# A change to a kernel

A Trainium2 kernel in raw Bass. Each change is traced through the code before it is run; then its result is given, and at the end why.

## The inputs

From the reference program:

~~~python
kernel_name = 'mk_macaron_d2_jaxref_r8_87f0fd'
~~~

The reference program's inputs, by name, type and shape:

~~~text
L0_attn_x: float32 [8, 256, 128]
L0_attn_ocr_context: float32 [4, 256, 128]
L0_attn_Wq: float32 [128, 128]
L0_attn_bq: float32 [128]
L0_attn_Wk: float32 [128, 128]
L0_attn_bk: float32 [128]
L0_attn_Wv: float32 [128, 128]
L0_attn_bv: float32 [128]
L0_attn_Wo: float32 [128, 128]
L0_attn_bo: float32 [128]
L0_attn_ocr_bias: float32 [128]
L0_ffn_Win: float32 [128, 64]
L0_ffn_bin_: float32 [64]
L0_ffn_W1: float32 [64, 16]
L0_ffn_b1: float32 [64, 16]
L0_ffn_W2: float32 [64, 16]
L0_ffn_b2: float32 [64]
L0_ffn_Wout: float32 [64, 128]
L0_ffn_bout: float32 [128]
L1_attn_W_dq: float32 [64, 128]
L1_attn_W_uq: float32 [128, 64]
L1_attn_W_dkv: float32 [64, 128]
L1_attn_W_uk: float32 [128, 64]
L1_attn_W_uv: float32 [128, 64]
L1_attn_W_o: float32 [128, 128]
L1_ffn_w_gate: float32 [352, 128]
L1_ffn_w_up: float32 [352, 128]
L1_ffn_w_down: float32 [128, 352]
~~~

## The kernel

This version passes the check below. Parts that the changes do not touch are left out, as marked.

~~~python
import numpy as np
import concourse.bass as bass
from concourse import mybir
from contextlib import ExitStack
B, S, D = 8, 256, 128
P = 128
H, HD = 16, 8
NT = B * S // P
M, INNER = 64, 16
KVL, QL = 64, 64
FI = 352
BLK = 16
NPART = 3
NQK = NPART * NPART * HD
NST = NQK + NPART
EPS = 1e-5
BAND = 2
BAND_UNIT = 10.0
QSCALE = BAND_UNIT / HD ** 0.5
HH = H // 2
HA = 9
HP = 11
NEG = -1e30
ROUND = 1.5 * 2.0 ** 22
EXP_BITS = 0x7F800000
TIE_DOWN = 1.0 - 2.0 ** -22
PACKED = [("bin2", 1), ("w1", INNER), ("b1", INNER), ("w2", INNER), ("b2", 1), ("win", M), ("wout", D), ("bout", D),
# ... lines 28 to 30 left out
PK_FFN = sum(w for _, w in PACKED[:8])
def build(nc, A, out_d):
    f32, bf16, i32 = mybir.dt.float32, mybir.dt.bfloat16, mybir.dt.int32
    ALU, ACT, AX = mybir.AluOpType, mybir.ActivationFunctionType, mybir.AxisListType
    ctx = ExitStack()
    sems = {}
    def sem(name):
        if name not in sems:
            sems[name] = ctx.enter_context(nc.semaphore(name))
        return sems[name]
    with ctx:
        def sb(name, shape, dt=f32):
            return ctx.enter_context(nc.sbuf_tensor(name, shape, dt))
        psum = ctx.enter_context(nc.psum_tensor("psum", [P, 8, 512], f32))
# ... lines 45 to 55 left out
        def packed(tensor, layout, name):
            lo = sum(w for _, w in layout[:[k for k, _ in layout].index(name)])
            return tensor[:, lo:lo + dict(layout)[name]]
# ... lines 59 to 80 left out
        def two(name, shape, dt=f32):
            return [sb(f"{name}{i}", shape, dt) for i in range(2)]
        stat = two("stat", [P, 4, 6])
        mv = two("mv", [P, 4, 2])
        carrier = sb("carrier", [P, 1])
        veps = two("veps", [P, 4])
        rstd = two("rstd", [P, 4])
        xn = two("xn", [P, 4, D])
        xT = two("xT", [D, 512])
        s_sb = two("s_sb", [P, 256])
        h_sb = two("h_sb", [P, INNER, 256])
        g_sb = two("g_sb", [P, 256])
        hv = two("hv", [P, 256])
        hsum = two("hsum", [P, 256])
        qk_f = [two("q_f", [D, 2, S]), two("k_f", [D, 2, S])]
        qk_r = [sb("q_r", [D, 2, S]), sb("k_r", [D, 2, S])]
        parts = [[sb(f"{t}_parts{i}", [D, 2, NPART, S], bf16) for i in range(4)] for t in "qk"]
        q_dram = nc.dram_tensor("q_dram", (2, B, NPART, NPART, HD, H, S), bf16).ap()
        k_dram = nc.dram_tensor("k_dram", (2, B, NPART, HD, H, S), bf16).ap()
        v_all = sb("v_all", [P, NT, H, HD])
        v_b = two("v_b", [P, 2, H, 32])
        qst = [sb(f"qst{i}", [NST, HH, S], bf16) for i in range(4)]
        kst = [sb(f"kst{i}", [NST, HH, S], bf16) for i in range(4)]
        nm3 = two("nm3", [P, HH, 3])
        nm = two("nm", [P, HH, 2])
        nmr = sb("nmr", [P, HH * 2])
        nmb = sb("nmb", [P, NPART, HH * 2], bf16)
        nmp = two("nmp", [P, NPART, 32])
        nmT = two("nmT", [NPART * 32, P], bf16)
        pexp = [h_sb[0][:, 4 * i:4 * i + 4].rearrange("p (e a) c -> p e (a c)", e=2) for i in range(4)]
        ou = two("ou", [P, 2, 2, P])
        rsum = sb("rsum", [P, 2, HH, 1])
        o_sb = two("o_sb", [P, 2, H, HD])
        oT = sb("oT", [D, 2, P])
        def quant_buffers(tag, width):
            return {k: sb(f"{tag}_{k}", [P, width]) for k in "vptq"} | \
                   {k: sb(f"{tag}_{k}", [P, width // BLK]) for k in ("am", "sc0", "sc1", "rr", "rs")}
        hbuf = quant_buffers("hb", 2 * FI)
        xbuf = quant_buffers("xb", 2 * D)
        fx_q = two("fx_q", [P, 2 * D])
        band_f = xbuf["v"][:, 0:P + 2 * BAND]
        mask_f, mask_f2 = (xbuf["t"][:, i * P:(i + 1) * P] for i in range(2))
        fxT = two("fxT", [D, 2 * P])
        sg = sb("sg", [P, 2, FI])
        hh = sb("hh", [P, 2, FI])
        hq = two("hq", [P, 2, FI])
        hT = [parts[i][3][:].rearrange("p e k t -> p (e k t)").bitcast(f32).rearrange("p (c t) -> p c t", c=3) for i in range(2)]
        block = ctx.enter_context(nc.Block())
        def wait(eng, name, value):
            if isinstance(value, int) and value <= 0:
                return
            eng.wait_ge(sem(name), value)
        def step(eng, which, ph, k):
            for name, v in ph["entry"].get((which, k), []):
                eng.wait_ge(sem(name), v)
            if which in ph:
                ph[which](eng, k + ph["first"], k % 2, lambda lag: 0 <= k - lag < ph["n"])
        def loop(eng, which, ph, lo, hi):
            if which in ph:
                with eng.Fori(lo // 2, hi // 2) as i:
                    ph[which](eng, 2 * i + ph["first"], 0, lambda lag: True)
                    ph[which](eng, 2 * i + (ph["first"] + 1), 1, lambda lag: True)
        def tiles(lo, n):
            return x[:, bass.ds(lo, n)]
        def ln_stats(dve, nu, par, lo, nt, ready):
            wait(dve, *ready)
            wait(dve, "ln_xn", nu)
            for t in range(nt):
                last = nc.vector.bn_stats(stat[par][:, t], x[:, bass.ds(lo + t, 1)].rearrange("p a d -> p (a d)"))
            last.then_inc(sem("ln_stat"), 1)
            dve.wait_ge(sem("ln_stat"), nu + 1)
            nc.vector.memset(carrier[:], 0.0)
            for t in range(nt):
                last = nc.vector.bn_aggr(mv[par][:, t], stat[par][:, t])
            last.then_inc(sem("ln_mv"), 1)
            dve.wait_ge(sem("ln_mv"), nu + 1)
            nc.vector.tensor_scalar(veps[par][:, 0:nt], mv[par][:, 0:nt, 1], EPS, None, ALU.add).then_inc(sem("ln_veps"), 1)
        def ln_norm(dve, nu, par, lo, nt, readers):
            dve.wait_ge(sem("ln_rstd"), nu + 1)
            for name, v in readers:
                wait(dve, name, v)
            for t in range(nt):
                last = nc.vector.tensor_scalar(xn[par][:, t], x[:, bass.ds(lo + t, 1)].rearrange("p a d -> p (a d)"),
                                               mv[par][:, t, 0:1], rstd[par][:, t:t + 1], ALU.subtract, ALU.mult)
            last.then_inc(sem("ln_xn"), 1)
        def ln_pool(pool, nu, par, nt):
            pool.wait_ge(sem("ln_veps"), nu + 1)
            nc.gpsimd.tensor_tensor(rstd[par][:, 0:nt], veps[par][:, 0:nt], mhalf[:, 0:nt], ALU.pow).then_inc(sem("ln_rstd"), 1)
        def xT_pe(pe, nu, tu, par):
            pe.wait_ge(sem("ln_xn"), nu + 1)
            wait(pe, "xT_copied", tu)
            for t in range(4):
                last = nc.tensor.transpose(bank[0][:, t * P:(t + 1) * P], xn[par][:, t], ident[:])
            last.then_inc(sem("xT_ps"), 1)
        def xT_act(act, tu, par, reader, count):
            act.wait_ge(sem("xT_ps"), tu + 1)
            wait(act, reader, count)
            nc.scalar.activation(xT[par][:], bank[0], ACT.Copy).then_inc(sem("xT_copied"), 1)
        def bias_pool(pool, lo, nt, bias, ready, value, done):
            pool.wait_ge(sem(ready), value)
            nc.gpsimd.tensor_tensor(tiles(lo, nt), tiles(lo, nt), bias[:].unsqueeze(1).to_broadcast([P, nt, D]), ALU.add).then_inc(sem(done), 1)
        G_FIRST = 3
        def ffn_phase(inst, nu0, tu0, x_ready, entry, quantise={}):
            f0 = 4 * inst
            def pe_s(pe, u, par):
                pe.wait_ge(sem("xT_copied"), u + (tu0 - f0) + 1)
                wait(pe, "f_s", u)
                nc.tensor.matmul(bank[1][0:M, 0:256], win[:], xT[par][:, 0:256], start=True, stop=True)
                nc.tensor.matmul(bank[1][M:P, 0:256], win[:], xT[par][:, 256:512], start=True, stop=True).then_inc(sem("f_sps"), 1)
            def pe_g(pe, u, par, js):
                if js[0] == 0:
                    wait(pe, "f_g", u - 1)
                for j in js:
                    if j < HA:
                        pe.wait_ge(sem("f_ha"), u * HA + (j + 1))
                    elif j < HP:
                        pe.wait_ge(sem("f_hd"), u * (HP - HA) + (j - HA + 1))
                    else:
                        pe.wait_ge(sem("f_sum"), (u + 1) * (INNER - HP))
                    last = nc.tensor.matmul(bank[2 + par][:, 0:256], dw2[:, j] if j < HP else ident[:],
                                            h_sb[par][:, j] if j < HP else hsum[par][:], start=(j == 0), stop=(j == HP))
                if js[-1] == HP:
                    last.then_inc(sem("f_gps"), 1)
            def pe_out(pe, u, par):
                pe.wait_ge(sem("f_g"), u + 1)
                wait(pe, "f_x", u - 1)
                for t in range(4):
                    r = slice(M * (t // 2), M * (t // 2) + M)
                    last = nc.tensor.matmul(bank[4 + 2 * par + t // 2][:, (t % 2) * P:(t % 2) * P + P], g_sb[par][r, (t % 2) * P:(t % 2) * P + P],
                                            wout[r, :], start=True, stop=True)
                last.then_inc(sem("f_ops"), 1)
            def pe_body(pe, k, par, there):
                if there(0):
                    xT_pe(pe, k + (nu0 - f0), k + (tu0 - f0), par)
                if there(2):
                    pe_out(pe, k - 2, par)
                if there(1):
                    pe_g(pe, k - 1, 1 - par, range(0, G_FIRST))
                if there(0):
                    pe_s(pe, k, par)
                if there(1):
                    pe_g(pe, k - 1, 1 - par, range(G_FIRST, HP + 1))
            def act_body(act, k, par, there):
                if there(0):
                    u = k
                    xT_act(act, u + (tu0 - f0), par, "f_sps", u - 1)
                    act.wait_ge(sem("f_sps"), u + 1)
                    wait(act, "f_gps", u - 1)
                    wait(act, "f_hv", (u - 1) * (INNER - HP))
                    nc.scalar.activation(s_sb[par][:], bank[1][:, 0:256], ACT.Identity, bias=bin2[:, 0:1]).then_inc(sem("f_s"), 1)
                    act.wait_ge(sem("f_s"), u + 1)
                    for j in range(HA):
                        nc.scalar.activation(h_sb[par][:, j], s_sb[par][:], ACT.Relu, bias=b1[:, j:j + 1], scale=w1[:, j:j + 1]).then_inc(sem("f_ha"), 1)
                if there(1):
                    u = k - 1
                    act.wait_ge(sem("f_gps"), u + 1)
                    wait(act, "f_ops", u - 1)
                    nc.scalar.activation(g_sb[1 - par][:], bank[3 - par][:, 0:256], ACT.Copy).then_inc(sem("f_g"), 1)
            def dve_hidden(dve, u, par):
                ns = INNER - HP
                dve.wait_ge(sem("f_s"), u + 1)
                wait(dve, "f_gps", u - 1)
                def hidden(out, j):
                    return nc.vector.tensor_scalar(out, s_sb[par][:], w1[:, j:j + 1], nb1[:, j:j + 1], ALU.mult, ALU.max)
                for i in range(ns):
                    j = HP + i
                    wait(dve, "f_sum", u * ns + max(i - 1, 0))
                    hidden(hv[i % 2][:], j).then_inc(sem("f_hv"), 1)
                    if i < HP - HA:
                        hidden(h_sb[par][:, HA + i], HA + i).then_inc(sem("f_hd"), 1)
                    if u in quantise:
                        for n in range(2 * i, min(2 * i + 2, STEPS)):
                            weight_step(dve, quantise[u], n)
                    dve.wait_ge(sem("f_hv"), u * ns + (i + 1))
                    if i == 0:
                        ins = nc.vector.tensor_scalar(hsum[par][:], hv[i % 2][:], w2[:, j:j + 1], b2e[:, 0:1], ALU.mult, ALU.add)
                    else:
                        dve.wait_ge(sem("f_sum"), u * ns + i)
                        ins = nc.vector.scalar_tensor_tensor(hsum[par][:], hv[i % 2][:], w2[:, j:j + 1], hsum[par][:], ALU.mult, ALU.add)
                    ins.then_inc(sem("f_sum"), 1)
            def dve_body(dve, k, par, there):
                if there(0):
                    nu = k + (nu0 - f0)
                    ln_stats(dve, nu, par, 4 * (k - f0), 4, x_ready(k - f0))
                if there(0):
                    ln_norm(dve, nu, par, 4 * (k - f0), 4, [("xT_ps", k + (tu0 - f0) - 1)])
                if there(1):
                    dve_hidden(dve, k - 1, 1 - par)
                if there(2):
                    u = k - 2
                    dve.wait_ge(sem("f_ops"), u + 1)
                    dve.wait_ge(sem("f_xb"), u + 1)
                    xs = tiles(4 * (u - f0), 4).rearrange("p (a t) d -> p a (t d)", a=2)
                    nc.vector.scalar_tensor_tensor(xs, psum[:, 4 + 2 * par:6 + 2 * par, 0:2 * P], 0.5, xs, ALU.mult, ALU.add).then_inc(sem("f_x"), 1)
            def pool_body(pool, k, par, there):
                if there(0):
                    ln_pool(pool, k + (nu0 - f0), par, 4)
                if there(1) and k - 1 in quantise:
                    weight_pool(pool, quantise[k - 1])
                if there(0):
                    bias_pool(pool, 4 * (k - f0), 4, hbout, "ln_xn", k + (nu0 - f0) + 1, "f_xb")
            return dict(pe=pe_body, act=act_body, dve=dve_body, pool=pool_body, first=f0, n=4, entry=entry)
        NSAVE = 16 * 2 * (NPART + 1)
        def proj_phase(inst, nu0, tu0, x_ready, entry, prepare):
            p0, l0 = 4 * inst, inst == 0
            wq, wk, wv = (wqT, wkT, wvT) if l0 else (wq1, wk1, wv1)
            def pe_qkv(pe, u, par):
                pe.wait_ge(sem("xT_copied"), u + (tu0 - p0) + 1)
                wait(pe, "p_qf", u - 1)
                nc.tensor.matmul(bank[2 + par], wq[:], xT[par][:], start=True, stop=True).then_inc(sem("p_qps"), 1)
                wait(pe, "p_kf", u - 1)
                nc.tensor.matmul(bank[4 + par], wk[:], xT[par][:], start=True, stop=True).then_inc(sem("p_kps"), 1)
                wait(pe, "p_v", u)
                for t in range(4):
                    last = nc.tensor.matmul(bank[1][:, t * P:(t + 1) * P], xT[par][:, t * P:(t + 1) * P], wv[:], start=True, stop=True)
                last.then_inc(sem("p_vps"), 1)
            def act_first(act, u, par, which, tag):
                act.wait_ge(sem(f"p_{tag}ps"), u + 1)
                wait(act, f"p_{tag}parts", u - 1)
                if not l0:
                    act.wait_ge(sem(f"p_dram{u % 4}"), NSAVE)
                ps = bank[(4 if which else 2) + par]
                if not l0:
                    how = dict(func=ACT.Copy)
                elif which == 0:
                    how = dict(func=ACT.Identity, bias=bqs[:, 0:1], scale=QSCALE)
                else:
                    how = dict(func=ACT.Identity, bias=bk[:, 0:1])
                nc.scalar.activation(qk_f[which][par][:], ps.rearrange("p (e t) -> p e t", e=2), **how)
                nc.scalar.activation(parts[which][u % 4][:, :, 0], ps.rearrange("p (e t) -> p e t", e=2), **how).then_inc(sem(f"p_{tag}f"), 1)
            def act_second(act, u, par, which, tag):
                act.wait_ge(sem(f"p_{tag}r"), u + 1)
                nc.scalar.activation(parts[which][u % 4][:, :, 1], qk_r[which][:], ACT.Copy).then_inc(sem(f"p_{tag}2"), 1)
            def split_first(eng, ops, u, par, which, tag):
                eng.wait_ge(sem(f"p_{tag}f"), u + 1)
                wait(eng, f"p_{tag}parts", u)
                ops.tensor_tensor(qk_r[which][:], qk_f[which][par][:], parts[which][u % 4][:, :, 0], ALU.subtract).then_inc(sem(f"p_{tag}r"), 1)
            def split_second(eng, ops, u, par, which, tag):
                eng.wait_ge(sem(f"p_{tag}2"), u + 1)
                ops.tensor_tensor(parts[which][u % 4][:, :, 2], qk_r[which][:], parts[which][u % 4][:, :, 1], ALU.subtract).then_inc(sem(f"p_{tag}parts"), 1)
            def sp_save(sp, u, par):
                sp.wait_ge(sem("p_qparts"), u + 1)
                sp.wait_ge(sem("p_kparts"), u + 1)
                for e in range(2):
                    el = bass.ds(2 * (u - p0) + e, 1)
                    for j in range(NPART):
                        sp.dma_start(q_dram[inst, el, :, j].rearrange("a i d h t -> (a d h) i t"), parts[0][u % 4][:, e]).then_inc(sem(f"p_dram{u % 4}"), 16)
                    sp.dma_start(k_dram[inst, el].rearrange("a j d h t -> (a d h) j t"), parts[1][u % 4][:, e]).then_inc(sem(f"p_dram{u % 4}"), 16)
            def dve_v(dve, u, par):
                dve.wait_ge(sem("p_vps"), u + 1)
                for t in range(4):
                    dst = v_all[:, bass.ds(4 * (u - p0) + t, 1)].rearrange("p a h d -> p (a h) d")
                    src = bank[1][:, t * P:(t + 1) * P].rearrange("p (h d) -> p h d", h=H)
                    if l0:
                        last = nc.vector.tensor_tensor(dst, src, bv[:].rearrange("p (h d) -> p h d", h=H), ALU.add)
                    else:
                        last = nc.vector.tensor_copy(dst, src)
                last.then_inc(sem("p_v"), 1)
            def pe_body(pe, k, par, there):
                if there(1):
                    pe_qkv(pe, k - 1, 1 - par)
                if there(0):
                    xT_pe(pe, k + (nu0 - p0), k + (tu0 - p0), par)
                for n in prepare.get(k - p0, []):
                    pe_prepare(pe, n)
            def act_body(act, k, par, there):
                if there(1):
                    act_first(act, k - 1, 1 - par, 0, "q")
                    act_first(act, k - 1, 1 - par, 1, "k")
                if there(0):
                    xT_act(act, k + (tu0 - p0), par, "p_vps", k - 1)
                for n in prepare.get(k - p0, []):
                    act_prepared(act, n)
                if there(1):
                    act_second(act, k - 1, 1 - par, 0, "q")
                    act_second(act, k - 1, 1 - par, 1, "k")
            def dve_body(dve, k, par, there):
                if there(0):
                    ln_stats(dve, k + (nu0 - p0), par, 4 * (k - p0), 4, x_ready(k - p0))
                if there(2):
                    split_second(dve, nc.vector, k - 2, par, 1, "k")
                if there(0):
                    ln_norm(dve, k + (nu0 - p0), par, 4 * (k - p0), 4, [("xT_ps", k + (tu0 - p0) - 1)])
                if there(1):
                    split_first(dve, nc.vector, k - 1, 1 - par, 1, "k")
                    dve_v(dve, k - 1, 1 - par)
            def pool_body(pool, k, par, there):
                if there(2):
                    split_second(pool, nc.gpsimd, k - 2, par, 0, "q")
                if there(0):
                    ln_pool(pool, k + (nu0 - p0), par, 4)
                if there(1):
                    split_first(pool, nc.gpsimd, k - 1, 1 - par, 0, "q")
                if l0 and there(0):
                    bias_pool(pool, 4 * (k - p0), 4, bo, "ln_xn", k + (nu0 - p0) + 1, "p_xb")
            def sp_body(sp, k, par, there):
                if there(2):
                    sp_save(sp, k - 2, par)
            return dict(pe=pe_body, act=act_body, dve=dve_body, pool=pool_body, sp=sp_body, first=p0, n=4, entry=entry)
        PR = HH // 2
        NSTACK = 16 * (1 + NPART)
        NROW = 16 * NPART
        def attn_phase(inst):
            l0 = inst == 0
            q0 = 4 * inst
            b0 = 8 * inst
            def heads(slot):
                return HH * (slot % 2)
            def sp_stack(sp, qd, slot):
                bpar = slot // 2
                el = bass.ds(2 * (qd - q0) + bpar, 1)
                wait(sp, "a_pv", PR * 4 * qd + PR * (slot - 3))
                hs = slice(heads(slot), heads(slot) + HH)
                sp.dma_start(qst[slot][0:NQK], q_dram[inst, el, :, :, :, hs].rearrange("a i j d h t -> (a i j d) h t")).then_inc(sem(f"a_stack{slot}"), 16)
                for i in range(NPART):
                    r = slice(i * NPART * HD, (i + 1) * NPART * HD)
                    sp.dma_start(kst[slot][r], k_dram[inst, el, :, :, hs].rearrange("a j d h t -> (a j d) h t")).then_inc(sem(f"a_stack{slot}"), 16)
            def pool_vb(pool, qd, bpar):
                wait(pool, "a_pv", PR * 4 * qd + PR * (2 * bpar - 2))
                nc.gpsimd.tensor_copy(v_b[bpar][:, :, :, 0:HD], v_all[:, bass.ds(4 * (qd - q0) + 2 * bpar, 2)]).then_inc(sem("a_vb"), 1)
            def sp_rows(sp, qd, slot):
                sp.wait_ge(sem("a_nTc"), 4 * qd + (slot + 1))
                for i in range(NPART):
                    sp.dma_start(qst[slot][NQK + i:NQK + i + 1].rearrange("o h (t q) -> o h t q", q=P),
                                 nmT[slot % 2][32 * i:32 * i + 2 * HH, :]).then_inc(sem(f"a_row{slot}"), 16)
            def pe_scores(pe, qd, slot, p):
                if p == 0:
                    pe.wait_ge(sem(f"a_stack{slot}"), NSTACK * (qd + 1))
                for e in range(2):
                    h = 2 * p + e
                    wait(pe, "a_max", HH * 4 * qd + (HH * slot + h - 1))
                    ps = bank[e]
                    q, k = qst[slot][0:NQK, h], kst[slot][0:NQK, h]
                    if l0:
                        nc.tensor.matmul(ps[:, 0:S], q[:, 0:P], k[:, 0:S], start=True, stop=True)
                        last = nc.tensor.matmul(ps[:, S:2 * S], q[:, P:S], k[:, 0:S], start=True, stop=True)
                    else:
                        nc.tensor.matmul(ps[:, 0:P], q[:, 0:P], k[:, 0:P], start=True, stop=False)
                        nc.tensor.matmul(ps[:, 0:P], identb[:], maskqk[:], start=False, stop=True)
                        nc.tensor.matmul(ps[:, P:2 * P], q[:, P:S], k[:, 0:P], start=True, stop=True)
                        nc.tensor.matmul(ps[:, 2 * P:3 * P], q[:, P:S], k[:, P:S], start=True, stop=False)
                        last = nc.tensor.matmul(ps[:, 2 * P:3 * P], identb[:], maskqk[:], start=False, stop=True)
                    last.then_inc(sem("a_s"), 1)
            def pe_shifted(pe, qd, slot, p):
                if p == 0:
                    pe.wait_ge(sem(f"a_row{slot}"), NROW * (qd + 1))
                wait(pe, "a_exp", PR * 4 * qd + (PR * slot + p - 1))
                for e in range(2):
                    h = 2 * p + e
                    ps = bank[4 + 2 * (p % 2) + e]
                    q, k = qst[slot][:, h], kst[slot][:, h]
                    if l0:
                        nc.tensor.matmul(ps[:, 0:P + BAND], k[:, 0:P], q[:, 0:P + BAND], start=True, stop=False)
                        nc.tensor.matmul(ps[:, 0:P + BAND], identb[:], bandm[:], start=False, stop=True)
                        nc.tensor.matmul(ps[:, P + BAND:S], k[:, 0:P], q[:, P + BAND:S], start=True, stop=True)
# ... lines 436 to 461 left out
            def pe_ouT(pe, qd, slot):
                pe.wait_ge(sem("a_ou"), 4 * qd + (slot + 1))
                wait(pe, "a_o", 4 * qd + slot)
                if l0:
                    wait(pe, "a_y", 2 * qd + slot // 2)
                for g in range(2):
                    for qt in range(2):
                        last = nc.tensor.transpose(bank[3][:, (2 * qt + g) * P:(2 * qt + g + 1) * P], ou[slot % 2][:, g, qt], ident[:])
                last.then_inc(sem("a_ouT"), 1)
            def pe_maxT(pe, qd, slot):
                pe.wait_ge(sem("a_nmp"), 4 * qd + (slot + 1))
                wait(pe, "a_nTc", 4 * qd + slot)
                wait(pe, "a_o", 4 * qd + (slot - 2))
                if l0 and slot % 2 == 0:
                    wait(pe, "a_y", 2 * qd + (slot // 2) - 1)
                nc.tensor.transpose(bank[3][0:NPART * 32, 0:P], nmp[slot % 2][:].rearrange("p i r -> p (i r)"), ident[:]).then_inc(sem("a_nT"), 1)
            def pe_oT(pe, qd, bpar):
                pe.wait_ge(sem("a_o"), 4 * qd + (2 * bpar + 2))
                for qt in range(2):
                    last = nc.tensor.transpose(bank[3][:, qt * P:(qt + 1) * P], o_sb[bpar][:, qt].rearrange("p h d -> p (h d)"), ident[:])
                last.then_inc(sem("a_oT"), 1)
            def pe_y(pe, qd, bpar):
                pe.wait_ge(sem("a_oTc"), 2 * qd + (bpar + 1))
                for qt in range(2):
                    last = nc.tensor.matmul(bank[3][:, qt * P:(qt + 1) * P], oT[:, qt], woT[:], start=True, stop=True)
                last.then_inc(sem("a_yps"), 1)
            def act_exp(act, qd, slot, p):
                act.wait_ge(sem("a_t"), PR * 4 * qd + (PR * slot + p + 1))
                wait(act, "a_pv", PR * 4 * qd + (PR * (slot - 1) + p + 1))
                w = 2 * S if l0 else S + P
                scale = 1.0 / BAND_UNIT if l0 else 1.0 / HD ** 0.5
                nc.scalar.activation(pexp[p][:, :, 0:w], psum[:, 4 + 2 * (p % 2):6 + 2 * (p % 2), 0:w], ACT.Exp, scale=scale).then_inc(sem("a_exp"), 1)
            def act_maxT(act, qd, slot):
                act.wait_ge(sem("a_nT"), 4 * qd + (slot + 1))
                wait(act, f"a_row{(slot - 2) % 4}", NROW * (qd + (1 if slot >= 2 else 0)))
                nc.scalar.activation(nmT[slot % 2][:], bank[3][0:NPART * 32, 0:P], ACT.Copy).then_inc(sem("a_nTc"), 1)
            def act_ou(act, qd, slot):
                act.wait_ge(sem("a_pv"), PR * 4 * qd + PR * (slot + 1))
                wait(act, "a_ouT", 4 * qd + (slot - 1))
                nc.scalar.activation(ou[slot % 2][:].rearrange("p g t q -> p (g t q)"), bank[2], ACT.Copy).then_inc(sem("a_ou"), 1)
            def act_oT(act, qd, bpar):
                act.wait_ge(sem("a_oT"), 2 * qd + (bpar + 1))
                wait(act, "a_yps", 2 * qd + bpar)
                nc.scalar.activation(oT[:].rearrange("d t q -> d (t q)"), bank[3][:, 0:2 * P], ACT.Copy).then_inc(sem("a_oTc"), 1)
            def dve_max(dve, qd, slot, p):
                for e in range(2):
                    h = 2 * p + e
                    dve.wait_ge(sem("a_s"), HH * 4 * qd + (HH * slot + h + 1))
                    if l0:
                        nc.vector.tensor_reduce(nm[slot % 2][:, h], bank[e].rearrange("p (t k) -> p t k", t=2), AX.X, ALU.max,
                                                negate=True).then_inc(sem("a_max"), 1)
                    else:
                        nc.vector.tensor_reduce(nm3[slot % 2][:, h], bank[e][:, 0:3 * P].rearrange("p (t k) -> p t k", t=3), AX.X, ALU.max,
                                                negate=True).then_inc(sem("a_max"), 1)
            def dve_split(dve, qd, slot):
                u = 4 * qd + slot
                dve.wait_ge(sem("a_max"), HH * 4 * qd + HH * (slot + 1))
                if not l0:
                    nc.vector.tensor_copy(nm[slot % 2][:, :, 0], nm3[slot % 2][:, :, 0])
                    nc.vector.tensor_tensor(nm[slot % 2][:, :, 1], nm3[slot % 2][:, :, 1], nm3[slot % 2][:, :, 2], ALU.min).then_inc(sem("a_nm"), 1)
# ... lines 522 to 547 left out
            def dve_y(dve, qd, bpar):
                dve.wait_ge(sem("a_yps"), 2 * qd + (bpar + 1))
                xs = tiles(4 * (qd - q0) + 2 * bpar, 2)
                nc.vector.tensor_tensor(xs, bank[3][:, 0:2 * P].rearrange("p (t d) -> p t d", t=2), xs, ALU.add).then_inc(sem("a_y"), 1)
            def pool_x(pool, qd, bpar):
                pool.wait_ge(sem("a_o"), 4 * qd + (2 * bpar + 2))
                xs = tiles(4 * (qd - q0) + 2 * bpar, 2)
                nc.gpsimd.tensor_tensor(xs, xs, o_sb[bpar][:].rearrange("p t h d -> p t (h d)"), ALU.add).then_inc(sem("a_x"), 1)
            def neighbour(qd, slot, by):
                return (qd + (slot + by) // 4, (slot + by) % 4)
            def unit(eng, which, qd, slot, has_prev, has_1, has_2, has_3):
                prev, n1, n2, n3 = (neighbour(qd, slot, k) for k in (-1, 1, 2, 3))
                done = has_prev and slot % 2 == 0
                db = (prev[0], prev[1] // 2)
                if which == "sp":
# ... lines 563 to 567 left out
                if which == "pool":
                    if slot % 2 == 0:
                        if has_2:
                            pool_vb(eng, n2[0], n2[1] // 2)
                        if done and not l0:
                            pool_x(eng, *db)
                    return
                for p in range(PR):
                    if which == "pe":
# ... lines 577 to 581 left out
                        elif has_prev:
                            pe_values(eng, *prev, PR - 1)
                        if p == 0 and has_1:
                            pe_maxT(eng, *n1)
                        if p == 1 and has_prev:
                            if has_1:
                                eng.wait_ge(sem("a_nTc"), 4 * n1[0] + (n1[1] + 1))
                            pe_ouT(eng, *prev)
                        if p == 2 and done and l0:
                            pe_oT(eng, *db)
                        if p == 3 and done and l0:
                            pe_y(eng, *db)
                    if which == "act":
                        act_exp(eng, qd, slot, p)
                        if p == 0 and has_prev:
                            act_ou(eng, *prev)
                        if p == 0 and has_1:
                            act_maxT(eng, *n1)
                        if p == 2 and done and l0:
                            act_oT(eng, *db)
                    if which == "dve":
                        if has_2:
                            dve_max(eng, *n2, p)
                        if p == 1 and has_prev:
                            dve_norm(eng, *prev)
                if which == "dve":
                    if has_2:
                        dve_split(eng, *n2)
                    if done and l0:
                        dve_y(eng, *db)
            last = (q0 + 3, 3)
            def saved(sp, c):
                sp.wait_ge(sem(f"p_dram{c}"), NSAVE * (inst + 1))
            def prefetch(eng, which):
                if which == "sp":
                    saved(eng, 0)
                    for slot in range(3):
                        sp_stack(eng, q0, slot)
            def front(eng, which):
                for name, v in {"pe": [("p_v", 4 * inst + 4), ("p_qf", 4 * inst + 4), ("p_kf", 4 * inst + 4)],
                                "pool": [("p_v", 4 * inst + 4)]}.get(which, []):
                    eng.wait_ge(sem(name), v)
                for slot in range(2):
                    if which == "pe":
                        for p in range(PR):
                            pe_scores(eng, q0, slot, p)
                            if slot == 1 and p == 1:
                                pe_maxT(eng, q0, 0)
                    if which == "dve":
# ... lines 631 to 639 left out
            def quad(eng, which, n, beside):
                if which == "sp" and n < 2:
                    for c in ((1,), (2, 3))[n]:
                        saved(eng, c)
# ... lines 644 to 673 left out
        STEPS = 8
        def quant_step(dve, n, src, width, bf, tag, count, par):
            nb = width // BLK
            def blocks(t):
                return t.rearrange("p (b k) -> p b k", k=BLK)
# ... lines 679 to 701 left out
        def quant_v_pool(pool, src, width, bf, tag, count):
            nb = width // BLK
            pool.wait_ge(sem(f"{tag}3"), count)
            nc.gpsimd.tensor_tensor(bf["v"][:, 0:width].rearrange("p (b k) -> p b k", k=BLK), src.rearrange("p (b k) -> p b k", k=BLK),
                                    bf["rs"][:, 0:nb].unsqueeze(2).to_broadcast([P, nb, BLK]), ALU.mult).then_inc(sem(f"{tag}4"), 1)
        def quant_pool(pool, dst, width, bf, tag, count, par, readers):
            nb = width // BLK
            p, t, q = (bf[k][:, 0:width] for k in "ptq")
            pool.wait_ge(sem(f"{tag}7"), count)
            nc.gpsimd.tensor_tensor(q, t, p, ALU.subtract).then_inc(sem(f"{tag}8"), 1)
            pool.wait_ge(sem(f"{tag}8"), count)
            for name, v in readers:
                wait(pool, name, v)
            nc.gpsimd.tensor_tensor(dst.rearrange("p (b k) -> p b k", k=BLK), q.rearrange("p (b k) -> p b k", k=BLK),
                                    bf[f"sc{par}"][:, 0:nb].unsqueeze(2).to_broadcast([P, nb, BLK]), ALU.mult).then_inc(sem(f"{tag}s"), 1)
        KB = (P, P, FI - 2 * P)
        def fp4_phase(inst, nu0, x_ready, entry):
            d0 = 8 * inst
            def pe_f(pe, u, par):
                pe.wait_ge(sem("xqs"), u + 1)
# ... lines 722 to 731 left out
            def pe_o(pe, u, par):
# ... lines 733 to 737 left out
                last.then_inc(sem("d_hTps"), 1)
                pe.wait_ge(sem("d_hT"), u + 1)
                pe.wait_ge(sem("d_x"), u + 1)
                for t in range(2):
# ... lines 742 to 745 left out
            def act_f(act, u, par):
                act.wait_ge(sem("d_xTps"), u + 1)
                wait(act, "d_ups", 2 * u - 2)
                nc.scalar.activation(fxT[par][:], bank[0][:, 0:2 * P], ACT.Copy).then_inc(sem("d_xT"), 1)
                for t in range(2):
                    act.wait_ge(sem("d_gps"), 2 * u + (t + 1))
                    wait(act, "d_h", 2 * u + t - 1)
                    nc.scalar.activation(sg[:, t], bank[1 + t][:, 0:FI], ACT.Silu).then_inc(sem("d_sg"), 1)
            def act_o(act, u, par):
                act.wait_ge(sem("d_hTps"), u + 1)
                nc.scalar.activation(hT[par][:, 0:2].rearrange("p c t -> p (c t)"), bank[5], ACT.Copy)
                nc.scalar.activation(hT[par][0:KB[2], 2], bank[6][0:KB[2], 0:2 * P], ACT.Copy).then_inc(sem("d_hT"), 1)
            def dve_body(dve, k, par, there):
                nu = k + (nu0 - d0)
                if there(3):
                    u = k - 3
                    wait(dve, "hq4", u + NW)
                    for t in range(2):
                        dve.wait_ge(sem("d_sg"), 2 * u + (t + 1))
                        dve.wait_ge(sem("d_ups"), 2 * u + (t + 1))
                        nc.vector.tensor_tensor(hh[:, t], bank[3 + t][:, 0:FI], sg[:, t], ALU.mult).then_inc(sem("d_h"), 1)
                if there(1):
                    ln_norm(dve, nu - 1, 1 - par, 2 * (k - d0) - 2, 2, [])
                    dve.wait_ge(sem("ln_xn"), nu)
                if there(3):
                    dve.wait_ge(sem("d_h"), 2 * (k - 3) + 2)
                def quantise(n):
                    if there(1):
                        quant_step(dve, n, xn[1 - par][:, 0:2].rearrange("p t d -> p (t d)"), 2 * D, xbuf, "xq", k, 1 - par)
                    if there(3):
                        quant_step(dve, n, hh[:].rearrange("p t n -> p (t n)"), 2 * FI, hbuf, "hq", k - 3 + NW + 1, 1 - par)
                for n in range(STEPS // 2):
                    quantise(n)
                if there(0):
                    ln_stats(dve, nu, par, 2 * (k - d0), 2, x_ready(k - d0))
                for n in range(STEPS // 2, STEPS):
                    quantise(n)
                if there(4):
                    u = k - 4
                    dve.wait_ge(sem("d_ops"), u + 1)
                    nc.vector.scalar_tensor_tensor(tiles(2 * (u - d0), 2), bank[7][:, 0:2 * P].rearrange("p (t d) -> p t d", t=2), 0.5,
                                                   tiles(2 * (u - d0), 2), ALU.mult, ALU.add).then_inc(sem("d_x"), 1)
            def pool_body(pool, k, par, there):
                if there(1):
                    quant_v_pool(pool, xn[1 - par][:, 0:2].rearrange("p t d -> p (t d)"), 2 * D, xbuf, "xq", k)
                if there(3):
                    quant_v_pool(pool, hh[:].rearrange("p t n -> p (t n)"), 2 * FI, hbuf, "hq", k - 3 + NW + 1)
                if there(0):
                    ln_pool(pool, k + (nu0 - d0), par, 2)
                if there(1):
                    quant_pool(pool, fx_q[1 - par][:], 2 * D, xbuf, "xq", k, 1 - par, [("d_xTps", k - 2)])
                if there(3):
                    quant_pool(pool, hq[1 - par][:].rearrange("p t n -> p (t n)"), 2 * FI, hbuf, "hq", k - 3 + NW + 1, 1 - par, [])
            def pe_body(pe, k, par, there):
                if there(2):
                    pe_f(pe, k - 2, par)
                if there(4):
                    pe_o(pe, k - 4, par)
            def act_body(act, k, par, there):
                if there(2):
                    act_f(act, k - 2, par)
                if there(4):
                    act_o(act, k - 4, par)
            return dict(pe=pe_body, act=act_body, dve=dve_body, pool=pool_body, first=d0, n=8, entry=entry)
        NW = 3
        def by_width(t):
            return t[:].rearrange("j (h d) -> j d h", d=HD)
# ... lines 813 to 818 left out
        def pe_prepare(pe, n):
            if n >= len(products):
                return pe_transpose(pe, n)
            dst, lhsT, rhs, needs = products[n]
            wait(pe, "c_pc", max(needs, n - 1))
            nc.tensor.matmul(bank[6 + n % 2][0:dst.shape[0], 0:D], lhsT, rhs, start=True, stop=True).then_inc(sem("c_pe"), 1)
        def act_prepared(act, n):
            act.wait_ge(sem("c_pe"), n + 1)
            if n >= len(products):
                return act_transposed(act, n)
            dst = products[n][0]
            nc.scalar.activation(dst[:], bank[6 + n % 2][0:dst.shape[0], 0:D], ACT.Copy).then_inc(sem("c_pc"), 1)
        weights = ((wgn[:].rearrange("p c k -> p (c k)"), 3 * D), (wun[:].rearrange("p c k -> p (c k)"), 3 * D), (wdn[:], FI))
        def weight_step(dve, c, n):
            src, width = weights[c]
            if n == 0:
                dve.wait_ge(sem("in_w"), NLOAD)
            quant_step(dve, n, src, width, hbuf, "hq", c + 1, (c + 1) % 2)
        def weight_pool(pool, c):
            src, width = weights[c]
            quant_v_pool(pool, src, width, hbuf, "hq", c + 1)
            quant_pool(pool, src, width, hbuf, "hq", c + 1, (c + 1) % 2, [])
# ... lines 841 to 851 left out
        def act_transposed(act, n):
            c = n - len(products)
            ps = bank[6 + n % 2]
            if c < 2:
                nc.scalar.activation((wgT, wuT)[c][:], ps[:, 0:FI], ACT.Copy).then_inc(sem("c_pc"), 1)
            else:
                nc.scalar.activation(wdT[:, 0:2].rearrange("p c d -> p (c d)"), ps[:, 0:2 * D], ACT.Copy)
                nc.scalar.activation(wdT[0:KB[2], 2], ps[0:KB[2], 2 * D:3 * D], ACT.Copy).then_inc(sem("c_pc"), 1)
        def ffn_constants(eng, which):
            if which == "dve":
                v = nc.vector
                eng.wait_ge(sem("in_f"), 16)
                eng.wait_ge(sem("c_id"), 1)
                v.tensor_scalar(nb1[:], b1[:], -1.0, None, ALU.mult).then_inc(sem("d_x"), 1)
                v.tensor_tensor(w2b1[:], w2[:], b1[:], ALU.mult).then_inc(sem("c_v"), 1)
                for j in range(HP):
                    v.tensor_scalar(dw2[:, j], ident[:], w2[:, j:j + 1], None, ALU.mult)
                eng.wait_ge(sem("c_v"), 1)
                v.tensor_reduce(b2s[:], w2b1[:, HA:INNER], AX.X, ALU.add).then_inc(sem("c_v"), 1)
                eng.wait_ge(sem("c_v"), 2)
                v.tensor_tensor(b2e[:], b2[:], b2s[:], ALU.add).then_inc(sem("c_small"), 1)
            if which == "dve" or which == "pe":
                eng.wait_ge(sem("c_small"), 1)
        def constants(eng, which, stage):
            g = nc.gpsimd
            if which != "pool":
                return
            for i in ((2,), (), (), (3,))[stage]:
                g.memset(kst[i][:], 1.0).then_inc(sem("c_const"), 1)
            if stage == 1:
                g.memset(mask_f[:], 0.0).then_inc(sem("c_m"), 1)
                g.memset(band_f[:], 1.0).then_inc(sem("c_b"), 1)
                eng.wait_ge(sem("c_m"), 1)
                g.affine_select(out=mask_f2[:], in_=mask_f[:], compare_op=ALU.is_ge, fill=NEG, base=0,
                                pattern=[[1, P]], channel_multiplier=-1).then_inc(sem("c_m"), 1)
                eng.wait_ge(sem("c_m"), 2)
                g.affine_select(out=mask_f[:], in_=mask_f[:], compare_op=ALU.is_ge, fill=NEG, base=0,
                                pattern=[[-1, P]], channel_multiplier=1).then_inc(sem("c_m"), 1)
                eng.wait_ge(sem("c_b"), 1)
                g.affine_select(out=band_f[:], in_=band_f[:], compare_op=ALU.is_ge, fill=0.0, base=0,
                                pattern=[[1, P + 2 * BAND]], channel_multiplier=-1).then_inc(sem("c_b"), 1)
                eng.wait_ge(sem("c_b"), 2)
                g.affine_select(out=band_f[:], in_=band_f[:], compare_op=ALU.is_ge, fill=0.0, base=2 * BAND,
                                pattern=[[-1, P + 2 * BAND]], channel_multiplier=1).then_inc(sem("c_b"), 1)
            if stage == 2:
                for i in range(2):
                    g.memset(v_b[i][:, :, :, HD:HD + 1], 1.0)
                    g.memset(v_b[i][:, :, :, HD + 1:], 0.0)
                    g.memset(nmp[i][:], 0.0)
        def biases(eng, which):
            if which != "sp":
                eng.wait_ge(sem("in_w"), NLOAD)
            if which == "dve":
                eng.wait_ge(sem("c_b"), 3)
                eng.wait_ge(sem("c_m"), 3)
                nc.vector.tensor_copy(identb[:], ident[:])
                nc.vector.tensor_copy(maskqk[:], mask_f[:])
                nc.vector.tensor_copy(maskkq[:], mask_f2[:])
                nc.vector.tensor_copy(bandm[:], band_f[:, BAND:P + 2 * BAND])
                nc.vector.tensor_copy(bandm2[:], band_f[:, 0:P + BAND]).then_inc(sem("c_masks"), 1)
                nc.vector.tensor_tensor(bqs[:], bq[:], ocr[:], ALU.add).then_inc(sem("c_q"), 1)
                eng.wait_ge(sem("c_q"), 1)
                nc.vector.tensor_scalar(bqs[:], bqs[:], QSCALE, None, ALU.mult).then_inc(sem("c_q"), 1)
            if which == "act":
                eng.wait_ge(sem("c_q"), 2)
            if which == "pe":
                eng.wait_ge(sem("c_masks"), 1)
        def early(t, n):
            return isinstance(t, int) and t < n
        ffn_a = ffn_phase(0, 0, 0, lambda t: (f"in_x{t}", 16), {}, {1: 0, 2: 1, 3: 2})
        proj_a = proj_phase(0, 4, 4, lambda t: ("f_x", t + 1),
                            {("pe", 1): [("f_x", 3)],
                             ("pe", 2): [("f_x", 4)]},
                            {2: (0, 1, 2), 3: (3, 4, 5), 4: (6, 7, 8)})
        attn_a = attn_phase(0)
        ffn_b = ffn_phase(1, 8, 8, lambda t: ("a_y", 2 * (t + 1)),
                          {("pe", 0): [("a_max", HH * 16)],
                           ("pe", 1): [("a_y", 8), ("a_exp", PR * 16)]})
        fp4_a = fp4_phase(0, 12, lambda t: ("f_x", 5) if early(t, 2) else ("f_x", 8),
                          {("pe", 2): [("f_x", 8),
                                       ("c_pc", len(products) + 3)],
                           ("act", 3): [("p_dram3", NSAVE)]})
        proj_b = proj_phase(1, 20, 12, lambda t: ("d_x", 1 + 2 * (t + 1)),
                            {("pe", 1): [("d_sg", 16), ("d_h", 16)],
                             ("pe", 2): [("d_hT", 8)]}, {})
        attn_b = attn_phase(1)
        fp4_b = fp4_phase(1, 24, lambda t: ("a_x", t + 1) if early(t, 2) else ("a_x", 8),
                          {("pe", 2): [("a_max", HH * 32), ("a_o", 32)],
                           ("act", 3): [("p_dram3", 2 * NSAVE)]})
        def program(eng, which):
            def run(ph, lo, hi):
                for k in range(lo, hi):
                    step(eng, which, ph, k)
            def both(ph, lo, hi, then, last=()):
                for k in range(lo, hi):
                    if which == "dve" and k in last:
                        step(eng, which, then, k - lo)
                        step(eng, which, ph, k)
                    else:
                        step(eng, which, ph, k)
                        step(eng, which, then, k - lo)
            def next_ffn(slot):
                if slot == 3 and which in ("dve", "pool"):
                    step(eng, which, ffn_b, 0)
            def next_fp4(slot):
                if slot >= 2:
                    step(eng, which, fp4_b, slot - 2)
            def attention(at, beside):
                at["front"](eng, which)
                for n in (0, 1, 3):
                    at["quad"](eng, which, n, beside)
                at["back"](eng, which)
            for k in range(4):
                step(eng, which, ffn_a, k)
                if k == 0:
                    ffn_constants(eng, which)
                constants(eng, which, k)
            if which == "sp":
                eng.wait_ge(sem("c_const"), 4)
            biases(eng, which)
            both(ffn_a, 4, 6, proj_a, (5,))
            run(proj_a, 2, 4)
            attn_a["prefetch"](eng, which)
            run(proj_a, 4, 6)
            attention(attn_a, next_ffn)
            if which in ("pe", "act"):
                step(eng, which, ffn_b, 0)
            run(ffn_b, 1, 3)
            both(ffn_b, 3, 6, fp4_a)
            run(fp4_a, 3, 4)
            loop(eng, which, fp4_a, 4, 8)
            run(fp4_a, 8, 9)
            both(fp4_a, 9, 12, proj_b, (11,))
            run(proj_b, 3, 4)
            attn_b["prefetch"](eng, which)
            run(proj_b, 4, 6)
            attention(attn_b, next_fp4)
            run(fp4_b, 2, 4)
            loop(eng, which, fp4_b, 4, 8)
            run(fp4_b, 8, 12)
        @block.sync
        def _(sp):
            xv = A["L0_attn_x"].rearrange("b (t p) d -> p (b t) d", p=P)
            sp.dma_start(x[:, 0:4], xv[:, 0:4]).then_inc(sem("in_x0"), 16)
            sp.dma_start(pk[:, 0:PK_FFN], A["packed"][:, 0:PK_FFN]).then_inc(sem("in_f"), 16)
            for c in range(1, 4):
                sp.dma_start(x[:, 4 * c:4 * c + 4], xv[:, 4 * c:4 * c + 4]).then_inc(sem(f"in_x{c}"), 16)
            sp.dma_start(pk[:, PK_FFN:], A["packed"][:, PK_FFN:]).then_inc(sem("in_w"), 16)
# ... lines 1000 to 1010 left out
        NLOAD = 16 * (2 + 4)
# ... lines 1012 to 1027 left out
        def _(dve):
            program(dve, "dve")
        @block.scalar
        def _(act):
            act.wait_ge(sem("in_f"), 16)
            nc.scalar.activation(hbout[:], bout[:], ACT.Copy, scale=0.5).then_inc(sem("c_hb"), 1)
            program(act, "act")
        @block.tensor
        def _(pe):
            pe.wait_ge(sem("c_id"), 1)
            pe.wait_ge(sem("in_f"), 16)
            program(pe, "pe")
def pack(inputs):
    def two(a):
        return np.concatenate([a, a], axis=0)
    def by_width(a):
        return np.swapaxes(a.reshape(a.shape[:-1] + (H, HD)), -1, -2).reshape(a.shape)
    def rows(a):
        return np.broadcast_to(a[None, :], (P, a.shape[0]))
# ... lines 1047 to 1056 left out
def kernel(**inputs):
# ... lines 1058 to 1063 left out
    A = {k: nc.dram_tensor(f"in_{k}", a.shape, mybir.dt.from_np(a.dtype), kind="ExternalInput").ap() for k, a in host.items()}
    out_d = nc.dram_tensor("out_x", (B, S, D), mybir.dt.float32, kind="ExternalOutput").ap()
# ... lines 1066 to 1068 left out
~~~

## The check

Each version is built for the chip and then run in the instruction-level simulator with its race detector on. The run must end, and the outputs must be finite and agree with the reference within bounds. A version can fail by a data race, a semaphore race, a deadlock, NaN or inf, wrong values, a read of memory that it has not written, or a refusal by the build. The simulator fills memory that was never written with NaN and refuses most reads of bytes that still belong to an earlier tile.

## Change 1, to the kernel above

~~~diff
--- before.py
+++ after.py
@@ -144,7 +144,7 @@
             return x[:, bass.ds(lo, n)]
         def ln_stats(dve, nu, par, lo, nt, ready):
             wait(dve, *ready)
-            wait(dve, "ln_xn", nu)
+            wait(dve, "ln_xn", nu - 1)
             for t in range(nt):
                 last = nc.vector.bn_stats(stat[par][:, t], x[:, bass.ds(lo + t, 1)].rearrange("p a d -> p (a d)"))
             last.then_inc(sem("ln_stat"), 1)
@@ -259,11 +259,13 @@
                         ins = nc.vector.scalar_tensor_tensor(hsum[par][:], hv[i % 2][:], w2[:, j:j + 1], hsum[par][:], ALU.mult, ALU.add)
                     ins.then_inc(sem("f_sum"), 1)
             def dve_body(dve, k, par, there):
-                if there(0):
-                    nu = k + (nu0 - f0)
+                nu = k + (nu0 - f0)
+                if k == f0:
                     ln_stats(dve, nu, par, 4 * (k - f0), 4, x_ready(k - f0))
                 if there(0):
                     ln_norm(dve, nu, par, 4 * (k - f0), 4, [("xT_ps", k + (tu0 - f0) - 1)])
+                if there(0) and there(-1):
+                    ln_stats(dve, nu + 1, 1 - par, 4 * (k + 1 - f0), 4, x_ready(k + 1 - f0))
                 if there(1):
                     dve_hidden(dve, k - 1, 1 - par)
                 if there(2):
@@ -273,15 +275,17 @@
                     xs = tiles(4 * (u - f0), 4).rearrange("p (a t) d -> p a (t d)", a=2)
                     nc.vector.scalar_tensor_tensor(xs, psum[:, 4 + 2 * par:6 + 2 * par, 0:2 * P], 0.5, xs, ALU.mult, ALU.add).then_inc(sem("f_x"), 1)
             def pool_body(pool, k, par, there):
-                if there(0):
+                if k == f0:
                     ln_pool(pool, k + (nu0 - f0), par, 4)
+                if there(0) and there(-1):
+                    ln_pool(pool, k + 1 + (nu0 - f0), 1 - par, 4)
                 if there(1) and k - 1 in quantise:
                     weight_pool(pool, quantise[k - 1])
                 if there(0):
                     bias_pool(pool, 4 * (k - f0), 4, hbout, "ln_xn", k + (nu0 - f0) + 1, "f_xb")
             return dict(pe=pe_body, act=act_body, dve=dve_body, pool=pool_body, first=f0, n=4, entry=entry)
         NSAVE = 16 * 2 * (NPART + 1)
-        def proj_phase(inst, nu0, tu0, x_ready, entry, prepare):
+        def proj_phase(inst, nu0, tu0, x_ready, entry, prepare, ahead):
             p0, l0 = 4 * inst, inst == 0
             wq, wk, wv = (wqT, wkT, wvT) if l0 else (wq1, wk1, wv1)
             def pe_qkv(pe, u, par):
@@ -355,20 +359,24 @@
                     act_second(act, k - 1, 1 - par, 0, "q")
                     act_second(act, k - 1, 1 - par, 1, "k")
             def dve_body(dve, k, par, there):
+                if there(0) and k - p0 not in ahead:
+                    ln_stats(dve, k + (nu0 - p0), par, 4 * (k - p0), 4, x_ready(k - p0))
                 if there(0):
-                    ln_stats(dve, k + (nu0 - p0), par, 4 * (k - p0), 4, x_ready(k - p0))
+                    ln_norm(dve, k + (nu0 - p0), par, 4 * (k - p0), 4, [("xT_ps", k + (tu0 - p0) - 1)])
                 if there(2):
                     split_second(dve, nc.vector, k - 2, par, 1, "k")
-                if there(0):
-                    ln_norm(dve, k + (nu0 - p0), par, 4 * (k - p0), 4, [("xT_ps", k + (tu0 - p0) - 1)])
+                if k + 1 - p0 in ahead:
+                    ln_stats(dve, k + 1 + (nu0 - p0), 1 - par, 4 * (k + 1 - p0), 4, x_ready(k + 1 - p0))
                 if there(1):
                     split_first(dve, nc.vector, k - 1, 1 - par, 1, "k")
                     dve_v(dve, k - 1, 1 - par)
             def pool_body(pool, k, par, there):
                 if there(2):
                     split_second(pool, nc.gpsimd, k - 2, par, 0, "q")
-                if there(0):
+                if there(0) and k - p0 not in ahead:
                     ln_pool(pool, k + (nu0 - p0), par, 4)
+                if k + 1 - p0 in ahead:
+                    ln_pool(pool, k + 1 + (nu0 - p0), 1 - par, 4)
                 if there(1):
                     split_first(pool, nc.gpsimd, k - 1, 1 - par, 0, "q")
                 if l0 and there(0):
@@ -922,7 +930,7 @@
         proj_a = proj_phase(0, 4, 4, lambda t: ("f_x", t + 1),
                             {("pe", 1): [("f_x", 3)],
                              ("pe", 2): [("f_x", 4)]},
-                            {2: (0, 1, 2), 3: (3, 4, 5), 4: (6, 7, 8)})
+                            {2: (0, 1, 2), 3: (3, 4, 5), 4: (6, 7, 8)}, (1, 2, 3))
         attn_a = attn_phase(0)
         ffn_b = ffn_phase(1, 8, 8, lambda t: ("a_y", 2 * (t + 1)),
                           {("pe", 0): [("a_max", HH * 16)],
@@ -933,7 +941,7 @@
                            ("act", 3): [("p_dram3", NSAVE)]})
         proj_b = proj_phase(1, 20, 12, lambda t: ("d_x", 1 + 2 * (t + 1)),
                             {("pe", 1): [("d_sg", 16), ("d_h", 16)],
-                             ("pe", 2): [("d_hT", 8)]}, {})
+                             ("pe", 2): [("d_hT", 8)]}, {}, (1, 2))
         attn_b = attn_phase(1)
         fp4_b = fp4_phase(1, 24, lambda t: ("a_x", t + 1) if early(t, 2) else ("a_x", 8),
                           {("pe", 2): [("a_max", HH * 32), ("a_o", 32)],
~~~

### Trace

**Step 1. The diff, hunk by hunk.**
- `ln_stats`: the wait on `ln_xn` drops from `nu` to `nu - 1`. It guards `stat`, `mv`, `veps` (two slots each).
- `ffn_phase` `dve_body`: `ln_stats` at `k == f0` only, then `ln_norm(k)`, then `ln_stats(nu + 1, 1 - par, ...)` when `there(0) and there(-1)`.
- `ffn_phase` `pool_body`: `ln_pool` moves the same way (`veps`, `rstd`, `ln_rstd`).
- `proj_phase`: new argument `ahead`; DVE norm now precedes `split_second`, and stats for units in `ahead` are issued a step early; pool follows.
- Calls: `proj_a` gets `(1, 2, 3)`, `proj_b` gets `(1, 2)`.

**Step 2. Is the weaker `ln_xn` wait enough for the two-slot buffers?** Unit numbers start at 0, 4, 8, 12, 20 and 24, all even, so slot equals `nu % 2`. Stats for unit 6 write `stat[0]`, `mv[0]`, `veps[0]`, last used by unit 4. The wait is `ln_xn >= 5`, which means norms 0 to 4 have finished: the reads of `mv[0]` and `rstd[0]` by unit 4 are over. The Pool read of `veps[0]` for unit 4 ended before `ln_rstd` reached 5, which norm 4 waited for. `stat[0]` was read by the `bn_aggr` of unit 4, and DVE waited for `ln_mv` 5. Pool writes `rstd[0]` for unit 6 after `ln_veps` 7, which follows that `ln_xn` wait. For units 0 and 1 the values are -1 and 0, and `wait` returns. Closed by `wait(dve, "ln_xn", nu - 1)`.

**Step 3. `carrier` and the same-engine reads.** The Trainium skill says a VectorE read after a VectorE write needs a semaphore. Inside `ln_stats` the `ln_stat` and `ln_mv` waits remain. `ln_norm` reads `mv` after `ln_rstd`, downstream of `ln_mv`. The next memset of `carrier` follows a wait on `ln_mv`, whose increment belongs to a later instruction in the same strict queue. Nothing is exposed.

**Step 4. Are stats still issued in rising `nu`, once each?** `ffn_a`: step 0 does 0 and 1, step 1 does 2, step 2 does 3; step 3 fails `there(-1)` because 4 is not below 4. `proj_a`: step 0 does 4 and 5, step 1 does 6, step 2 does 7; step 3 looks for 4 in `ahead` and does none. `ffn_b`: 8 and 9, then 10, 11. `proj_b`: step 0 does 20 and 21, step 1 does 22, step 2 none (3 is not in `ahead`), step 3 does 23. `fp4` keeps 12 to 19 and 24 to 31. Pool uses the same conditions, so the counts match. Only `fp4` phases go through `loop`, so `k` in the changed bodies is an integer; in the loop `nu - 1` is an expression form that `ln_norm(dve, nu - 1, ...)` already uses.

**Step 5. Does an early `x_ready` wait stand before its own producer on DVE?** This is the serious deadlock question.
- `ffn_a` step 0 waits `in_x1`, a load with no dependence on DVE; steps 1 and 2 wait `in_x2` and `in_x3`.
- `proj_a`: `ffn_a` step 4 issues `f_x` 3 (u = 2) before `proj_a` step 0, which needs 1 and 2. At k = 5, `k in last` puts `proj_a` step 1 first; its stats for unit 2 need `f_x` 3, already issued. `ffn_a` step 5 then issues `f_x` 4, and `proj_a` step 2 needs 4.
- `proj_b`: `d_x` starts with one from `nb1`. `fp4_a` step 9 finishes u = 5, making 7; step 0 of `proj_b` needs 3 and 5. Step 10 makes 8; stats for unit 2 need 7. At k = 11 `proj_b` step 2 goes first and waits for no new `d_x`. `fp4_a` step 11 makes 9, and step 3 needs 9. That is why 3 is absent from `(1, 2)`.

**Step 6. `ffn_b` step 0 inside attention.** `next_ffn` runs it at slot 3 for DVE and Pool, and now it also needs `a_y` 4. The body of `quad` is partly left out. The call order is quads 0, 1, 3; the old wait `a_y` 2 is already beyond what quad 0 has by its slot 3. In the last quad, `unit` at slot 0 issues the second `a_y` of quad 2 and slot 2 issues the first of quad 3, so 7 precede slot 3; 4 is met. Later steps need 6 and 8, after `back`. Which quad calls it is not printed, but the printed order points to the last.

**Step 7. Does Pool's order cross DVE's?** `proj_a` step 0: DVE does stats 4, norm 4, stats 5; Pool does `ln_pool` 4, `ln_pool` 5, then the bias waiting `ln_xn` 5. No cycle. In step 1 Pool does `ln_pool` 6 before `split_first` q of unit 0; that waits for DVE norm 5 and `f_x` 3 only, while norm 5 needs `ln_rstd` 6 from step 0 and `xT_ps` 4. In step 2 Pool's `split_second` q waits `p_q2` 1, from ACT step 1; ACT there needs `p_qr` 1, from Pool step 1, and `ln_xn` 6 through PE, both earlier. In `ffn_a` step 2, Pool does `ln_pool` 3 before `weight_pool`; DVE issues stats 3 before `dve_hidden`. The orders agree.

**Step 8. DVE norm ahead of `split_second`.** At `proj_b` step 3 DVE does stats 23, then norm 23, which needs `ln_rstd` 24. Pool first does `split_second` q of unit 1, needing `p_q2` 2 from ACT step 2. ACT step 2 needs `p_kparts` 0, `xT_ps` from norm 22 and `p_qr` 2; none needs DVE's delayed `split_second` k of unit 1. ACT step 3's `act_first` k of unit 2 needs `p_kparts` 1, issued at DVE step 2. `split_second` still precedes `split_first`, so `qk_r[1]` stays guarded by `p_kparts`.

**Step 9. Early reads of `x`.** Stats of unit k + 1 read tiles 4(k+1) onward. Pool's bias for those tiles waits `ln_xn` of unit k + 1, after norm, thus after the stats. Contents are final: `in_x`, `f_x`, `a_y` or `d_x` is waited for. `xn` overwrites keep the `xT_ps` reader. At `fp4_a` step 0 the wait is `ln_xn` 11, covering norm 10, last user of `mv[0]`; `fp4` still waits `ln_xn` explicitly before quantising.

**Step 10. Weighing.** No ordering is lost and no wait precedes its producer in the printed lines; arithmetic is unchanged. The riskiest new access is stats of unit nu + 1 overwriting `mv[1 - par]` while norm nu may run; it uses the other slot, and `ln_xn >= nu` closes the older reader. The residual risk is the unprinted `quad` placement. The forecast is a pass.

Verdict before the run: it passes the check (chance of passing: 92 in 100).

### Result

The version passed the check. It also gave the right result on a Trainium2 chip.

## Why change 1 passed

A near version deadlocked:

~~~text
DeadlockException: Deadlock detected!
simulate(): machine quiescent with 24 timeline(s) still parked — deadlock:
  Core 0: DVE waits for an instruction of its own.
  The program has branches, so an instruction said to be still to come may never run.
  Core 0: DVE is stuck at I-2674 (EventSemaphore, just before kernel.py:149): d_x (Sem124) is 8 and must be >= 9. DVE I-2696 (TensorScalarPtr, kernel.py:794) would add 1, but comes 17 instructions after this wait, on the same engine; 6 more instructions would add to it.
[cut]
~~~

From that version to this one:

~~~diff
--- before.py
+++ after.py
@@ -286,5 +286,5 @@
             return dict(pe=pe_body, act=act_body, dve=dve_body, pool=pool_body, first=f0, n=4, entry=entry)
         NSAVE = 16 * 2 * (NPART + 1)
-        def proj_phase(inst, nu0, tu0, x_ready, entry, prepare):
+        def proj_phase(inst, nu0, tu0, x_ready, entry, prepare, ahead):
             p0, l0 = 4 * inst, inst == 0
             wq, wk, wv = (wqT, wkT, wvT) if l0 else (wq1, wk1, wv1)
@@ -360,5 +360,5 @@
                     act_second(act, k - 1, 1 - par, 1, "k")
             def dve_body(dve, k, par, there):
-                if k == p0:
+                if there(0) and k - p0 not in ahead:
                     ln_stats(dve, k + (nu0 - p0), par, 4 * (k - p0), 4, x_ready(k - p0))
                 if there(0):
@@ -366,5 +366,5 @@
                 if there(2):
                     split_second(dve, nc.vector, k - 2, par, 1, "k")
-                if there(0) and there(-1):
+                if k + 1 - p0 in ahead:
                     ln_stats(dve, k + 1 + (nu0 - p0), 1 - par, 4 * (k + 1 - p0), 4, x_ready(k + 1 - p0))
                 if there(1):
@@ -374,7 +374,7 @@
                 if there(2):
                     split_second(pool, nc.gpsimd, k - 2, par, 0, "q")
-                if k == p0:
+                if there(0) and k - p0 not in ahead:
                     ln_pool(pool, k + (nu0 - p0), par, 4)
-                if there(0) and there(-1):
+                if k + 1 - p0 in ahead:
                     ln_pool(pool, k + 1 + (nu0 - p0), 1 - par, 4)
                 if there(1):
@@ -931,5 +931,5 @@
                             {("pe", 1): [("f_x", 3)],
                              ("pe", 2): [("f_x", 4)]},
-                            {2: (0, 1, 2), 3: (3, 4, 5), 4: (6, 7, 8)})
+                            {2: (0, 1, 2), 3: (3, 4, 5), 4: (6, 7, 8)}, (1, 2, 3))
         attn_a = attn_phase(0)
         ffn_b = ffn_phase(1, 8, 8, lambda t: ("a_y", 2 * (t + 1)),
@@ -942,5 +942,5 @@
         proj_b = proj_phase(1, 20, 12, lambda t: ("d_x", 1 + 2 * (t + 1)),
                             {("pe", 1): [("d_sg", 16), ("d_h", 16)],
-                             ("pe", 2): [("d_hT", 8)]}, {})
+                             ("pe", 2): [("d_hT", 8)]}, {}, (1, 2))
         attn_b = attn_phase(1)
         fp4_b = fp4_phase(1, 24, lambda t: ("a_x", t + 1) if early(t, 2) else ("a_x", 8),
~~~

The place most easily broken is the wait for residual tiles in `ln_stats`, now issued a step early. DVE runs its instructions in order and itself increments `d_x`, so a wait ahead of its own increment never ends. That rule follows from the code's issue order and is what the message reports.

In `both(fp4_a, 9, 12, proj_b, (11,))`, DVE runs `proj_b` step 2 before `fp4_a` step 11. By then `d_x` is 8: one from `nb1`, and seven from `fp4_a` units 0 to 6. Statistics of projection unit 3 need `1 + 2 * (3 + 1)`, which is 9, and the ninth comes from step 11.

The near version issued them in step 2, through `if there(0) and there(-1):`. Its message matches: `d_x` "is 8 and must be >= 9", with the next increment "17 instructions after this wait, on the same engine".

The passing version uses `if k + 1 - p0 in ahead:` with `(1, 2)` for `proj_b`. Unit 3 falls to `if there(0) and k - p0 not in ahead:` in step 3, after step 11. `proj_a` may keep 3: its step 2 follows `ffn_a` step 5, the source of `f_x` 4.

Slot reuse is held by `wait(dve, "ln_xn", nu - 1)`, since `stat`, `mv`, `veps` and `rstd` have two slots.

The trace in hindsight. The forecast was right. Step 5 decided it: it counted `d_x` 7, 8 and 9 and said why 3 is absent from `(1, 2)`; the near run shows that very wait stuck at 8. Step 2 correctly closed the slot reuse.

Step 8 is false in its counts for `proj_b`, where u runs from 4 to 7. "`p_q2` 2" is 6, "`p_kparts` 0" is 4, "`p_qr` 2" is 6, and "`p_kparts` 1" is 5. Each is four too low; the producing steps it names are right, so its conclusion stands.

Step 6 rested on the left-out body of `quad`: "the printed order points to the last" is a guess. A call in the second quad would find only 3 of the 4 `a_y` needed. The passing run settles that doubt.

To carry over. When a wait is moved a step earlier on an engine that also raises that semaphore, count the increments the engine has already issued there, above all in a merged step where the order of the two phases is swapped.
